# A change to a kernel

A Trainium2 kernel in raw Bass. Each change is traced through the code before it is run; then its result is given, and at the end why.

## The inputs

From the reference program:

~~~python
kernel_name = 'mk_conv_preact_d2_conv_nchw32_a29c12'
~~~

The reference program's inputs, by name, type and shape:

~~~text
x: float32 [16, 32, 256, 256]
L0_conv_w_c1: float32 [8, 32]
L0_conv_w_c2: float32 [128, 8]
L0_conv_weight1: float32 [4, 32, 32, 3, 3]
L0_conv_weight2: float32 [4, 32, 32, 3, 3]
L0_conv_weight3: float32 [4, 32, 32, 3, 3]
L1_conv_weight: float32 [32, 32, 64, 64]
L1_conv_bias: float32 [32, 1, 1]
~~~

## The kernel

This version passes the check below. Parts that the changes do not touch are left out, as marked.

~~~python
import numpy as np
import concourse.bass as bass
from concourse import mybir
from contextlib import ExitStack
P = 128
C = 32
IMG = 256
W2 = IMG + 2
E = 4
TAPS = 9
Q = 4
CHUNK = 2
# ... lines 13 to 20 left out
def constants():
# ... lines 22 to 30 left out
    masks[:, 1] = (q == 0) / WSCALE
    masks[:, 2] = (q >= 2) / (WSCALE * HALF)
    masks[:, 3] = (q <= 1) / (WSCALE * HALF)
# ... lines 34 to 40 stand in the diff
    with ExitStack() as ctx:
        sb = lambda n, s, d=f32: ctx.enter_context(nc.sbuf_tensor(n, s, d))
        ps = lambda n, s, d=f32: ctx.enter_context(nc.psum_tensor(n, s, d))
        sem = lambda n: ctx.enter_context(nc.semaphore(n))
        cst = sb("cst", [P, NCONST])
        same_group, to_group, to_channel, ident = (cst[:, i * P:(i + 1) * P] for i in range(4))
        mask = lambda i: cst[:, 5 * P + i:5 * P + i + 1]
        zero = mask(4)
        x_in = {k: sb(f"x_in_{k}", [P, 6, IMG]) for k in "CAB"}
        st_in = {k: sb(f"st_in_{k}", [P, 4, 512]) for k in "AB"}
        res = {k: sb(f"res_{k}", [P, n, IMG]) for k, n in (("C", 2), ("A", 6), ("B", 6), ("D", 4))}
        out = {k: sb(f"out_{k}", [P, n, IMG]) for k, n in (("C", 2), ("A", 6), ("B", 6), ("D", 4))}
        ring = [{k: sb(f"ring{n}_{k}", [P, 2, SLOTS * CHUNK, W2], f16) for k in "AB"} for n in range(3)]
        xn = sb("xn", [P, CHUNK, IMG])
        ex = [sb(f"ex{n}", [P, E, 6, C]) for n in range(3)]
        mixed = sb("mixed", [P, E, 6, C])
# ... lines 57 to 63 stand in the diff
        alpha = sb("alpha", [P, 3])
        final_scale = sb("final_scale", [P, 1])
        wc1_in = sb("wc1_in", [8, C])
        wc1t = sb("wc1t", [P, 8])
        wc1r = sb("wc1r", [8, P])
        wc2_in = sb("wc2_in", [P, 8])
        wc2t = sb("wc2t", [8, P])
        ones = sb("ones", [P, P])
# ... lines 72 to 78 stand in the diff
        stq = sb("stq", [P, 3])
        norm_next = sb("norm_next", [P, 2])
        norm_now = sb("norm_now", [P, 2])
# ... lines 82 to 86 left out
        mx = sb("mx", [P, C])
        lg = sb("lg", [P, C, E])
        ex_l = sb("ex_l", [P, C, E])
# ... lines 90 to 99 stand in the diff
        first_in = [sem(f"first{i}_in") for i in range(4)]
        loaded, sq_done, mx_done, sc_done, tr_done, ex_done, zeroed, dch, pch, ach, tiny, res_zeroed, rings_zeroed, passed = (
            sem(n) for n in ("loaded", "sq_done", "mx_done", "sc_done", "tr_done", "ex_done", "zeroed",
                             "dch", "pch", "ach", "tiny", "res_zeroed", "rings_zeroed", "passed"))
        x_here = {k: sem(f"x_here_{k}") for k in "CAB"}
        st_here = {k: sem(f"st_here_{k}") for k in "AB"}
        res_here = {k: sem(f"res_here_{k}") for k in "CABD"}
        stored = {k: sem(f"stored_{k}") for k in "CABD"}
        hi_ready = [sem(f"hi{n}_ready") for n in range(3)]
        lo_ready = [sem(f"lo{n}_ready") for n in range(3)]
        b_ready = [sem(f"b{n}_ready") for n in range(3)]
        conv_done = [sem(f"conv{n}_done") for n in range(3)]
        x1_ready, x1_stat, stat_read, bn1_aggr = (sem(n) for n in ("x1_ready", "x1_stat", "stat_read", "bn1_aggr"))
        w_mixed = [sem(f"w{n}_mixed") for n in range(3)]
# ... lines 114 to 122 stand in the diff
        @block.sync
        def _(sp):
            sp.dma_start(cst[:], consts).then_inc(loaded, 16)
            for n in range(3):
                sp.dma_start(stage[:, n, :], experts_d[n].rearrange("e o c h w -> (e o) (c h w)")).then_inc(loaded, 16)
# ... lines 128 to 134 stand in the diff
            xs = lambda s, q: xq[s, q]
            x1q = x1d.rearrange("s (b e) c a w -> s e a c b w", e=2)
            x1s = lambda s, q: x1q[s, q // 2, q % 2]
            xflat = x.rearrange("s c (r h) w -> s (c r) (h w)", r=4)
            def load_x(buf, s, b0, n):
                for q in range(Q):
                    sp.dma_start(x_in[buf][q * C:(q + 1) * C, 0:n, :], xs(s, q)[:, bass.ds(b0, n), :]).then_inc(x_here[buf], 16)
# ... lines 142 to 167 left out
            for half in range(2):
                with sp.Fori(half * S // 2, (half + 1) * S // 2) as s:
                    nxt = sp.snap((s + 1) % S)
                    n0 = sp.snap(s * NCH)
                    sp.wait_ge(turned, s * 8 + 1)
# ... lines 173 to 176 left out
                    with sp.Fori(0, 3) as i:
                        ni = sp.snap(n0 + i * 6)
                        for k, buf in ((0, "A"), (1, "B")):
# ... lines 180 to 182 left out
                            sp.wait_ge(lo_ready[0], ni + (3 * g + 3) + 1)
# ... lines 184 to 187 left out
                    for g, buf in ((7, "A"), (8, "B")):
                        sp.wait_ge(x1_ready, n0 + (3 * g + 1) + 1)
                        store_out(buf, s, 6 * g - 4)
                        sp.wait_ge(lo_ready[0], n0 + (3 * g + 3) + 1)
# ... lines 192 to 201 left out
                    nxt2 = sp.snap((s + 2) % S)
                    sp.wait_ge(stat_read, s * 8 + 8)
                    sp.sem_inc(passed, 1)
# ... lines 205 to 210 left out
                    sp.wait_ge(turned, s * 8 + 9)
                    r0 = sp.snap(s * ROWS - half * (M // 2)) if half else s * ROWS
                    for i, at in ((0, half), (1, 1 - half)):
                        for j in range(ROWS):
                            sp.dma_start(turned_d[bass.ds(r0 + j, 1), i, at].rearrange("a i x -> (a i) x"),
                                         w_cols[i][j * C:(j + 1) * C].rearrange("p x o -> p (x o)")).then_inc(turned_out, 16)
                    sp.wait_ge(x1_ready, n0 + NCH + 1)
# ... lines 218 to 225 stand in the diff
                    sp.wait_ge(x_here[k], 64 * (n * S + 1))
# ... lines 227 to 233 stand in the diff
        def copy_b(engine, n, slot):
            a, b = ring[n]["A"], ring[n]["B"]
            s0 = slot * CHUNK
# ... lines 237 to 249 left out
        def _(pe):
# ... lines 251 to 260 left out
            nc.tensor.matmul(prep_ps[:, 0:8], wc1r[:], cst[0:8, 3 * P:3 * P + 8], start=True, stop=True)
            nc.tensor.matmul(prep_ps2[0:8, 0:P], wc2_in[:], ident, start=True, stop=True).then_inc(tr_done, 1)
            pe.wait_ge(tiny, 2)
            def group_mean(k):
                pe.wait_ge(mean_ready, k + 1)
                nc.tensor.matmul(prep_ps[:, 0:1], same_group, mv[:, 0:1], start=True, stop=True).then_inc(gm_ready, 1)
# ... lines 267 to 273 left out
            def logits(k):
                pe.wait_ge(hid_ready, k + 1)
                nc.tensor.matmul(prep_ps2[:, 0:P], hbs[:], wc2t[:], start=True, stop=True).then_inc(log_ps, 1)
            def conv(n, t, slot, count, first):
                pe.wait_ge(b_ready[n], count + (1 + CREDIT))
                emptied = x1_ready if n == 2 else lo_ready[n + 1]
                pe.wait_ge(emptied, (count if first else count - 1) + 1)
# ... lines 281 to 321 left out
        def _(act):
# ... lines 323 to 330 left out
            def softmax_exp(k):
                act.wait_ge(lg_ready, k + 1)
                nc.scalar.activation(ex_l[:], lg[:], ACT.Exp, scale=1.0 / TEMP).then_inc(exp_ready, 1)
            def b_ring(n, slot, count):
                act.wait_ge(lo_ready[n], count + 1 + 1)
                act.wait_ge(conv_done[n], count - 2 + CREDIT)
                copy_b(nc.scalar.copy, n, slot).then_inc(b_ready[n], 1)
            def hi(n, t, edges, count):
# ... lines 339 to 349 left out
                last.then_inc(hi_ready[n], 1)
# ... lines 351 to 362 left out
            with act.Fori(0, S) as s:
                n0 = act.snap(s * NCH)
                step(n0, 2)
                with act.Fori(0, 4) as i:
                    ni = act.snap(n0 + i * 6)
# ... lines 368 to 374 left out
        def _(dve):
            n_ch = [0]
            def link(ins):
                n_ch[0] += 1
                ins.then_inc(dch, 1)
                dve.wait_ge(dch, n_ch[0])
# ... lines 381 to 387 stand in the diff
            nc.vector.memset(minus_half[:], -0.5)
            link(nc.vector.memset(ones[:], 1.0))
            ones_done = n_ch[0]
            for n in range(3):
                for counter in (conv_done[n], b_ready[n]):
                    dve.sem_inc(counter, CREDIT)
                dve.sem_inc(lo_ready[n], 1)
                dve.sem_inc(w_ready[n], 1)
            for counter in (x1_ready, x1_stat, *stored.values()):
                dve.sem_inc(counter, 1)
            nc.vector.memset(dev[:, 0:1], 0.0).then_inc(zeroed, 1)
            dve.wait_ge(ach, 1)
            link(nc.vector.tensor_scalar(alpha[:], norms[:], 1e-15, None, ALU.max))
            link(nc.vector.tensor_tensor(final_scale[:], alpha[:, 0:1], alpha[:, 1:2], ALU.mult))
            link(nc.vector.scalar_tensor_tensor(final_scale[:], final_scale[:], HALF / WSCALE, alpha[:, 2:3], ALU.mult, ALU.mult))
            link(nc.vector.reciprocal(alpha[:], alpha[:]))
            link(nc.vector.tensor_scalar(alpha[:], alpha[:], WSCALE, None, ALU.mult))
# ... lines 405 to 411 stand in the diff
                    first_stats(k - 2)
                dve.wait_ge(tr_done, k + 1)
# ... lines 414 to 421 left out
            link(nc.vector.tensor_copy(wc1t[:], prep_ps[:, 0:8]))
# ... lines 423 to 426 left out
            link(ins)
            dve.sem_inc(turned_out, 1)
            dve.sem_inc(turned, 1)
            def turn_rising(i):
                cols = bass.ds(i * 16, 16)
                nc.vector.tensor_copy(w_cols[0][:, cols, :], w_rows[:, :, cols].rearrange("p o x -> p x o")).then_inc(turned, 1)
            def turn_falling(i):
                src = w_rows[:, :, M - 16 * i:M - 16 * (i + 1):-1]
                nc.vector.tensor_copy(w_cols[1][:, 16 * i:16 * (i + 1), :], src.rearrange("p o x -> p x o")).then_inc(turned, 1)
            dk = [0]
            def chain(ins, n_before):
                dk[0] += 1
                ins.then_inc(dch, 1)
                dve.wait_ge(dch, n_before + dk[0])
            def take_mean(k, nb):
                dve.sem_inc(passed, 1)
                nc.vector.bn_aggr(mv[:], bn0[:].rearrange("p a b -> p (a b)")).then_inc(mean_ready, 1)
# ... lines 444 to 454 left out
            def take_hidden(k, nb):
                dve.wait_ge(hid_ps, k + 1)
                nc.vector.tensor_scalar(hbs[:], prep_ps[0:8, 0:P], 0.0, None, ALU.max).then_inc(hid_ready, 1)
            def take_logits(k, nb):
                dve.wait_ge(log_ps, k + 1)
                lp = prep_ps2[:, 0:P].rearrange("p (o e) -> p o e", e=E)
                chain(nc.vector.tensor_reduce(mx[:], lp, AX.X, ALU.max), nb)
                nc.vector.tensor_tensor(lg[:], lp, mx[:].unsqueeze(2).to_broadcast([P, C, E]), ALU.subtract
                                        ).then_inc(lg_ready, 1)
            def take_coeff(k, nb):
                dve.wait_ge(exp_ready, k + 1)
                chain(nc.vector.tensor_reduce(den[:], ex_l[:], AX.X, ALU.add), nb)
                chain(nc.vector.reciprocal(rden[:], den[:]), nb)
                nc.vector.tensor_tensor(coeff[:].rearrange("p e o -> p o e"), ex_l[:],
                                        rden[:].unsqueeze(2).to_broadcast([P, C, E]), ALU.mult).then_inc(coeff_ready, 1)
# ... lines 470 to 473 left out
            def lo(n, t, edges, count):
                dve.wait_ge(hi_ready[n], count + 1)
# ... lines 476 to 478 left out
                for b, k, sc in spans(n, edges, base):
                    at = lambda kind: ring[n]["A"][:, kind, slot * CHUNK + b:slot * CHUNK + b + k, 1:1 + IMG]
# ... lines 481 to 485 left out
                last.then_inc(lo_ready[n], 1)
            def x1(t, buf, at_block, uses, bn_slot, count):
# ... lines 488 to 530 left out
            with dve.Fori(0, S) as s:
# ... lines 532 to 570 left out
                dve.sem_inc(passed, 1)
                chain(nc.vector.bn_aggr(mv1_now[:], bn1[:].rearrange("p a b -> p (a b)")), nb)
                nc.vector.tensor_copy(mv1[:, bass.ds(s, 1), :].rearrange("p a b -> p (a b)"), mv1_now[:]).then_inc(bn1_aggr, 1)
                dve.wait_ge(bn1_aggr, k1)
                assert dk[0] == per_sample
        @block.gpsimd
        def _(pool):
# ... lines 578 to 586 left out
            def norms_of(k, pb):
                pool.wait_ge(stq_ready, k + 1)
                pool.sem_inc(passed, 1)
# ... lines 590 to 595 left out
                pool.sem_inc(passed, 1)
            pk = [0]
            def link(ins, before):
                pk[0] += 1
                ins.then_inc(pch, 1)
                pool.wait_ge(pch, before + pk[0])
                pool.sem_inc(passed, 1)
            def weights(n, k, pb):
# ... lines 604 to 610 left out
                pool.sem_inc(passed, 1)
            def normalise(t, buf, at_block, here, count, pb):
                if here is not None:
                    pool.wait_ge(x_here[buf], here)
                pool.wait_ge(lo_ready[0], count + 1)
                pool.wait_ge(conv_done[0], count - 2 + CREDIT)
                pool.wait_ge(b_ready[0], count - 1 + CREDIT)
                pool.sem_inc(passed, 1)
                s0 = (t % SLOTS) * CHUNK
                hi, lo = (ring[0]["A"][:, k, s0:s0 + CHUNK, 1:1 + IMG] for k in range(2))
                if t == NCH - 1:
                    nc.gpsimd.memset(ring[0]["A"][:, 0, s0:s0 + CHUNK, :].rearrange("p a b -> p (a b)").bitcast(f32), 0.0).then_inc(hi_ready[0], 1)
                    nc.gpsimd.memset(ring[0]["A"][:, 1, s0:s0 + CHUNK, :].rearrange("p a b -> p (a b)").bitcast(f32), 0.0).then_inc(lo_ready[0], 1)
                    return
                src = x_in[buf][:, at_block:at_block + CHUNK, :]
                nc.gpsimd.tensor_scalar(hi, src, norm_now[:, 0:1], norm_now[:, 1:2], ALU.mult, ALU.add).then_inc(hi_ready[0], 1)
                link(nc.gpsimd.tensor_scalar(xn[:], src, norm_now[:, 0:1], norm_now[:, 1:2], ALU.mult, ALU.add), pb)
                pool.wait_ge(hi_ready[0], count + 1)
                nc.gpsimd.tensor_tensor(lo, xn[:], hi, ALU.subtract).then_inc(lo_ready[0], 1)
            def start(k, count, here, pb):
                pool.wait_ge(lo_ready[0], count + 1)
                pool.sem_inc(passed, 1)
                link(nc.gpsimd.tensor_scalar(norm_now[:], norm_next[:], 1.0, None, ALU.mult), pb)
                for n in range(3):
                    normalise(n, "C", 2 * n, here if n == 0 else None, count + n, pb)
                    pool.wait_ge(coeff_ready, k)
                    pool.wait_ge(w_ready[n], k)
                    pool.sem_inc(passed, 1)
# ... lines 639 to 665 left out
M = 64
KY = 16
def spectral_constants():
# ... lines 669 to 671 left out
    c, s = c65[:, :M], s65[:, :M]
# ... lines 673 to 676 left out
    by_pair = np.concatenate([np.arange(0, IMG, 2), np.arange(1, IMG, 2)])
    i = np.arange(M // 2)
    ky = np.stack([i, np.where(i, M - i, M // 2)], 1).reshape(-1)
    back_h = np.concatenate([c.T[ky], s.T[ky]], 0)[:, by_pair]
    back_w = np.concatenate([(c + s).T, (c - s).T], 0) / (IMG * IMG)
# ... lines 682 to 685 left out
MW2 = 2 * (M + 1)
NH = M + 1
WAVE = 256.0
XSCALE = 64.0
OFF_W, OFF_BACK = 2 * NH, 2 * NH + 4 * MW2
OFF_GROUP = OFF_BACK + 2 * IMG
OFF_PICK = OFF_GROUP + P
NSPEC = OFF_PICK + C
ROWS = 4
ROWS = 4
def load_weights(engine, turned_d, k, t, wt, here):
    rows = turned_d[ROWS * k + t]
    if k or t:
        engine.dma_start(wt[:, t, :], rows.rearrange("a h i x -> (a h i) x")).then_inc(here, 16)
        return
    engine.dma_start(wt[0:2 * C, t, :], rows[0].rearrange("h i x -> (h i) x")).then_inc(here, 16)
# ... lines 702 to 708 stand in the diff
    with ExitStack() as ctx:
# ... lines 710 to 721 stand in the diff
        root = sb("root", [P, S])
        var = sb("var", [P, S])
        expo = sb("expo", [P, S])
        ones = sb("ones", [P, P])
        spread = sb("spread", [P, 2, S, C])
        norm = sb("norm", [P, 2, S, C])
        scale_now = [sb(f"scale_now{i}", [P, C]) for i in range(2)]
# ... lines 729 to 735 stand in the diff
        y_mid = sb("y_mid", [P, 2, C])
        fs = [sb(f"fs{i}", [P, 2, 2, 4, NS, M]) for i in range(2)]
        f_mid = sb("f_mid", [C, P])
# ... lines 739 to 749 stand in the diff
        block = ctx.enter_context(nc.Block())
        xv = x1d.rearrange("s p c a w -> s p c (a w)")
# ... lines 752 to 763 stand in the diff
            def store(half, q, last_n):
                sp.wait_ge(f_ready, last_n + 3)
                for m in range(2):
# ... lines 767 to 769 left out
            def sample(s, n, q=None):
                for g in range(8):
                    sp.wait_ge(lo_ready, 2 * n + (2 * (8 + g - NX) + 2))
                    load(s, g)
                    if isinstance(s, int) and s == 1:
# ... lines 775 to 777 left out
            def some_weights(g):
                load_weights(sp, turned_d, g // 4, g % 4, wt[g // 4], w_here)
            for k in range(1, NS):
                sample(k, (k - 1) * 8)
            with sp.Fori(0, S // NS - 1) as q:
                for k in range(NS):
                    sample(sp.snap(q * NS + (NS + k)), sp.snap(q * (NS * 8) + (NS + k - 1) * 8), None if k else q)
            store(0, S // NS - 1, (S - 1) * 8 + 3)
            store(1, S // NS - 1, (S - 1) * 8 + 7)
            for b in range(NX):
                sp.wait_ge(x_here[b], 16 * 2 * S)
            for half in range(2):
                sp.wait_ge(f_out[half], 64 * (S // NS) + 1)
            sp.wait_ge(mid_out, 16 * S + 1)
# ... lines 792 to 798 stand in the diff
            pe.wait_ge(sp_ready, 1)
            nc.tensor.matmul(bs[0][:, 0:S * C], ones[:], spread[:, 0].rearrange("p s c -> p (s c)"), start=True, stop=True)
            nc.tensor.matmul(bs[1][:, 0:S * C], ones[:], spread[:, 1].rearrange("p s c -> p (s c)"), start=True, stop=True).then_inc(pw, 1)
            def over_h(g, n):
# ... lines 803 to 808 stand in the diff
                        for a in range(2):
                            cols = slice(a * IMG + wc * P, a * IMG + (wc + 1) * P)
# ... lines 811 to 813 left out
                last.then_inc(y_ps, 1)
            def over_w(g, n):
                buf = g % 2
                pe.wait_ge(y_ready, n + 3)
                pe.wait_ge(f_ready, n + 1)
# ... lines 819 to 821 left out
                                            part_w(cs, wc), start=(k == 0), stop=(k == 3))
                last.then_inc(f_ps, 1)
# ... lines 824 to 829 stand in the diff
            def two(n, g, ahead=True):
                over_h(g + 1, n + 1)
# ... lines 832 to 836 left out
            with pe.Fori(0, S - 1) as s:
                with pe.Fori(0, 2) as i:
                    n = pe.snap(s * 8 + i * 4)
                    two(n, 0)
                    two(pe.snap(n + 2), 2)
                middle(s)
# ... lines 843 to 845 left out
            middle(S - 1)
        @block.vector
        def _(dve):
            k = [0]
            def link(ins):
                k[0] += 1
                ins.then_inc(dch, 1)
# ... lines 853 to 864 stand in the diff
            dve.wait_ge(pw, 1)
            link(nc.vector.tensor_copy(gm[:, 0], bs[0][:, 0:S]))
            link(nc.vector.tensor_tensor(dev[:], mv[:, :, 0], gm[:, 0], ALU.subtract))
            link(nc.vector.tensor_tensor(dev[:], dev[:], dev[:], ALU.mult))
            nc.vector.tensor_tensor(var[:], dev[:], mv[:, :, 1], ALU.add).then_inc(prep, 1)
            dve.wait_ge(pw, 2)
            link(nc.vector.tensor_scalar(dev[:], bs[1][:, 0:S], EPS, None, ALU.add))
            link(nc.vector.tensor_tensor(raw[:], gm[:, 0], gm[:, 0], ALU.mult))
            nc.vector.tensor_tensor(raw[:], raw[:], dev[:], ALU.add).then_inc(prep, 1)
            dve.wait_ge(pch, 2)
            link(nc.vector.tensor_tensor(gm[:, 1], gm[:, 1], raw[:], ALU.mult))
            link(nc.vector.tensor_tensor(gm[:, 1], gm[:, 1], root[:], ALU.mult))
            link(nc.vector.tensor_scalar(gm[:, 1], gm[:, 1], 1.0 / (XSCALE * WAVE), None, ALU.mult))
            link(nc.vector.tensor_scalar(gm[:, 0], root[:], XSCALE, None, ALU.mult))
# ... lines 879 to 881 left out
            nc.vector.tensor_tensor(spread[:, 1], bc(1), pb, ALU.mult).then_inc(sp_ready, 1)
            dve.wait_ge(pw, 3)
            link(nc.vector.tensor_copy(norm[:, 0].rearrange("p s c -> p (s c)"), bs[0][:, 0:S * C]))
            link(nc.vector.tensor_copy(norm[:, 1].rearrange("p s c -> p (s c)"), bs[1][:, 0:S * C]))
# ... lines 886 to 890 left out
            last.then_inc(norm_ready, 1)
            def take_scale(s, even):
                nc.vector.tensor_copy(scale_now[even][:], norm[:, 0, bass.ds(s, 1), :].rearrange("p a c -> p (a c)")).then_inc(now_ready, 1)
                dve.wait_ge(now_ready, s + 1)
            def lo(g, j, n, even):
                dve.wait_ge(hi_ready, n * 2 + (j + 1))
                part = lambda t: t[:, 2 * j:2 * j + 2, :].rearrange("p c w -> p (c w)")
                ch = 4 * g + 2 * j
                nc.vector.scalar_tensor_tensor(part(xl[g % NX]), part(xt[g % NX]), scale_now[even][:, ch:ch + 1], part(xh[g % NX]),
                                               ALU.mult, ALU.subtract).then_inc(lo_ready, 1)
            def take_y(g, n, s):
# ... lines 902 to 911 stand in the diff
            def sample(s, even, last):
                snap = (lambda v: v) if isinstance(s, int) else dve.snap
                n0 = snap(s * 8)
                for g in range(8):
                    if g == 2 and not last:
                        take_scale(snap(s + 1), 1 - even)
# ... lines 918 to 921 left out
            dve.wait_ge(norm_ready, 1)
# ... lines 923 to 926 left out
            with dve.Fori(0, S // 2 - 1) as pair:
                for even in range(2):
                    sample(dve.snap(pair * 2 + even), even, False)
# ... lines 930 to 932 left out
        def _(pool):
            pool.wait_ge(prep, 2)
            nc.gpsimd.tensor_tensor(gm[:, 1], dev[:], expo[:], ALU.pow).then_inc(pch, 1)
            nc.gpsimd.tensor_tensor(root[:], raw[:], expo[:], ALU.pow).then_inc(pch, 1)
        @block.scalar
        def _(act):
            def hi(g, n, use, even):
                act.wait_ge(x_here[g % NX], use * 16)
                act.wait_ge(y_ps, n + 1)
                for j in range(2):
                    part = lambda t: t[:, 2 * j:2 * j + 2, :].rearrange("p c w -> p (c w)")
# ... lines 944 to 949 stand in the diff
                    act.wait_ge(f_out[half], q * 64 + 1)
                act.wait_ge(f_ps, n + 3)
                rs = lambda sign: rs_now[:, sign, g:g + 1]
                made = b2[buf][:, 0:MW2].rearrange("p (t n) -> p t n", t=2)
                nc.scalar.activation(fs[half][:, 0, :, k, e, :], made[:, :, 0:M], ACT.Copy, scale=rs(0))
                nc.scalar.activation(fs[half][:, 1, 0, k, e, :], made[:, 0, M:0:-1], ACT.Copy, scale=rs(0))
                nc.scalar.activation(fs[half][:, 1, 1, k, e, :], made[:, 1, M:0:-1], ACT.Copy, scale=rs(1)).then_inc(f_ready, 1)
            def sample(s, q, e, last):
                snap = (lambda v: v) if isinstance(s, int) else act.snap
                nc.scalar.copy(rs_mid[:], gm[:, 1, bass.ds(s, 1)])
                nc.scalar.copy(rs_now[:].rearrange("p t g -> p t (g)"), rsq[:, :, bass.ds(s, 1), :].rearrange("p t s g -> p t (s g)")
                               ).then_inc(rs_ready, 1)
                act.wait_ge(rs_ready, s + 1)
                n0 = snap(s * 8)
                even = e % 2
                for g in range(9):
                    if g == 5 and not last:
                        act.wait_ge(now_ready, s + 2)
                    if g < 5 or g < 8 and not last:
# ... lines 969 to 974 stand in the diff
                                     bs[0][0:C, 0:MW2].rearrange("c (t n) -> c t n", t=2)[:, :, 0:M], ACT.Copy,
                                     scale=rs_mid[0:C]).then_inc(mid_ready, 1)
                act.wait_ge(mid_ready, s + 2)
                act.dma_start(fm_d[s], f_mid[:]).then_inc(mid_out, 16)
            act.wait_ge(norm_ready, 1)
            act.wait_ge(now_ready, 1)
            for g in range(3):
                hi(g, g, 1, 0)
            with act.Fori(0, S // NS - 1) as q:
                for e in range(NS):
                    sample(act.snap(q * NS + e), q, e, False)
            for e in range(NS):
                sample(S - NS + e, S // NS - 1, e, e == NS - 1)
def build_mix(nc, f_d, fm_d, turned_d, t_d, wt, back, bias_bc, spec, bias, S):
# ... lines 989 to 991 left out
    NCK = M // 2 // T
    XQ = 16
    NQ = M // XQ
    with ExitStack() as ctx:
        sb = lambda n, s: ctx.enter_context(nc.sbuf_tensor("m_" + n, s, f32))
        ps = lambda n, s: ctx.enter_context(nc.psum_tensor("m_" + n, s, f32))
        sem = lambda n: ctx.enter_context(nc.semaphore("m_" + n))
        ft = sb("ft", [P, M, T, 2, S])
        f_raw = [sb(f"f_raw{i}", [P, T, S, M]) for i in range(2)]
        to = [sb(f"to{i}", [P, C, M]) for i in range(2)]
        half_is = sb("half_is", [P, 2])
        bank = [ps(f"bank{i}", [P, XQ, T * C]) for i in range(2)]
        f_here = [sem(f"f_here{i}") for i in range(2)]
        w_here = [sem(f"w_here{i}") for i in range(2)]
        gone = [sem(f"gone{i}") for i in range(2)]
        ft_dve, ft_act, made, taken_dve, taken_act, masks, consts_here = (
            sem(n) for n in ("ft_dve", "ft_act", "made", "taken_dve", "taken_act", "masks", "consts_here"))
# ... lines 1009 to 1011 left out
        def _(sp):
            def load_modes(k):
                own = 0 if k else 1
                for part in range(2 * own):
                    for g, modes in ((0, f_d[part, 0, :, 0]), (1, fm_d[:, :, part * M:(part + 1) * M].rearrange("b i x -> i b x"))):
                        p = slice((2 * part + g) * C, (2 * part + g + 1) * C)
                        sp.dma_start(f_raw[k % 2][p, 0], modes).then_inc(f_here[k % 2], 16)
                sp.dma_start(f_raw[k % 2][:, own:T].rearrange("p t b x -> p (t b x)"),
                             f_d[:, :, :, T * k + own:T * k + T].rearrange("a h i r b x -> (a h i) (r b x)")).then_inc(f_here[k % 2], 16)
            def store(k):
                sp.wait_ge(taken_dve, (k + 1) * NQ)
                sp.wait_ge(taken_act, (k + 1) * NQ)
                sp.dma_start(t_d[T * k:T * k + T].rearrange("t g b o x -> (t g b) (o x)"), to[k % 2][:].rearrange("p o x -> p (o x)")
                             ).then_inc(gone[k % 2], 16)
            for k in range(NCK):
# ... lines 1027 to 1030 left out
                if k >= 2:
                    sp.wait_ge(made, (k - 1) * NQ)
# ... lines 1033 to 1035 left out
                if k == 3:
                    sp.dma_start(back[:], spec[:, OFF_BACK:OFF_BACK + 2 * IMG]).then_inc(consts_here, 16)
                    sp.dma_start(bias_bc[:], bias.rearrange("c a b -> (a b) c").to_broadcast([P, C])).then_inc(consts_here, 16)
# ... lines 1039 to 1041 left out
            for i in range(2):
                sp.wait_ge(gone[i], 16 * (NCK // 2))
        @block.tensor
        def _(pe):
            for n in steps:
# ... lines 1047 to 1059 left out
                last.then_inc(made, 1)
        def quarter(n):
            return slice(n % NQ * XQ, (n % NQ + 1) * XQ)
        def modes(engine, g, n, multiply):
# ... lines 1064 to 1067 left out
        def take(engine, copy, rows, n, taken):
            k = n // NQ
            engine.wait_ge(made, n + 1)
            if k >= 2 and n % NQ == 0:
                engine.wait_ge(gone[k % 2], 16 * (k // 2))
            for t in rows:
                p = slice(t * 2 * S, (t + 1) * 2 * S)
                last = copy(to[k % 2][p, :, quarter(n)], bank[n % 2][p, :, t * C:(t + 1) * C].rearrange("p x o -> p o x"))
            last.then_inc(taken, 1)
        @block.vector
        def _(dve):
            multiply = lambda o, i, m: nc.vector.tensor_scalar(o, i, m, None, ALU.mult)
            dve.wait_ge(masks, 1)
            for n in range(NQ):
                modes(dve, 0, n, multiply).then_inc(ft_dve, 1)
            for n in steps:
                take(dve, nc.vector.tensor_copy, (0, 1), n, taken_dve)
                if n + NQ in steps:
                    modes(dve, 0, n + NQ, multiply).then_inc(ft_dve, 1)
        @block.scalar
        def _(act):
            multiply = lambda o, i, m: nc.scalar.activation(o, i, ACT.Copy, scale=m)
            act.wait_ge(masks, 1)
            for n in range(NQ):
                modes(act, 1, n, multiply).then_inc(ft_act, 1)
            for n in steps:
                take(act, nc.scalar.copy, (2, 3), n, taken_act)
                if n + NQ in steps:
                    modes(act, 1, n + NQ, multiply).then_inc(ft_act, 1)
        @block.gpsimd
        def _(pool):
            for i in range(4):
# ... lines 1100 to 1106 stand in the diff
    O_PS, O_READY, ONE = 2, 4, 1
    with ExitStack() as ctx:
        sb = lambda n, s: ctx.enter_context(nc.sbuf_tensor("i_" + n, s, f32))
        ps = lambda n, s: ctx.enter_context(nc.psum_tensor("i_" + n, s, f32))
        sem = lambda n: ctx.enter_context(nc.semaphore("i_" + n))
        back_h, back_w = back[:, 0:IMG], back[:, IMG:2 * IMG]
# ... lines 1113 to 1119 stand in the diff
        zeroed, u_ps, u_ready, o_ps, o_ready = (sem(n) for n in ("zeroed", "u_ps", "u_ready", "o_ps", "o_ready"))
        t_here = sem("t_here")
        t2_ready = [sem(f"t2_ready{i}") for i in range(2)]
        x_here = [sem(f"x_here{i}") for i in range(NB)]
        gone = [sem(f"gone{i}") for i in range(NB)]
        block = ctx.enter_context(nc.Block())
        xv = x1d.rearrange("s p c a w -> s p c (a w)")
        ov = out_d.rearrange("s c (p a) w -> s p c (a w)", p=P)
        tv = t_d.rearrange("r g s o x -> s (r g) o x")
# ... lines 1129 to 1151 stand in the diff
            for b in range(NB):
                sp.wait_ge(gone[b], 16 * 2 * S + ONE)
            sp.wait_ge(t_here, 32 * (S + 1))
        @block.tensor
        def _(pe):
            def over_ky(c, n):
                if n is not None:
                    pe.wait_ge(u_ready, n - 1 + ONE)
                nc.tensor.matmul(ub[c % 2][:, 0:IMG], t2[c // 16][:, c % 16, :], back_h, start=True, stop=True).then_inc(u_ps, 1)
            pe.wait_ge(t2_ready[0], 3)
            over_ky(0, None)
            with pe.Fori(0, S) as s:
                n0 = pe.snap(s * C)
                for c in range(C):
# ... lines 1166 to 1172 left out
                    for a in range(2):
                        last = nc.tensor.matmul(ob[c % 4][:, a * IMG:(a + 1) * IMG], u[c % 2][:, a * P:(a + 1) * P], back_w,
                                                start=True, stop=True)
                    last.then_inc(o_ps, 1)
        def spread(engine, copy, diagonal, h, half, k, used):
            engine.wait_ge(u_ps, used + ONE)
            cs = slice(8 * half, 8 * half + 8)
            ins = copy(t2[h][diagonal * M:(diagonal + 1) * M, cs, diagonal * M:(diagonal + 1) * M], tt[h * M:(h + 1) * M, cs])
            if half:
                ins.then_inc(t2_ready[h], 1)
        def spread_next(engine, copy, diagonal, c, n0, s):
            if c == 20:
                engine.wait_ge(t_here, s * 32 + 64)
            for at, h, half, used in ((20, 0, 0, 16), (24, 0, 1, 16), (28, 1, 0, 24), (31, 1, 1, 32)):
                if c == at:
                    spread(engine, copy, diagonal, h, half, s, n0 + used)
        @block.scalar
        def _(act):
            def sample(s, n0):
                for c in range(C):
                    act.wait_ge(u_ps, n0 + (c + 1) + ONE)
                    act.wait_ge(o_ps, n0 + (c - 1) + O_PS)
                    nc.scalar.copy(u[c % 2][:], ub[c % 2][:, 0:IMG]).then_inc(u_ready, 1)
                    spread_next(act, nc.scalar.copy, 0, c, n0, s)
            act.wait_ge(zeroed, 1)
            act.wait_ge(t_here, 32)
            for h in range(2):
                nc.scalar.copy(t2[h][0:M, :, 0:M], tt[h * M:(h + 1) * M]).then_inc(t2_ready[h], 1)
            with act.Fori(0, S) as s:
                sample(s, act.snap(s * C))
        @block.vector
        def _(dve):
            for counter, n in ((o_ps, O_PS), (o_ready, O_READY), *((v, ONE) for v in (u_ready, u_ps, *gone, *t2_ready))):
                dve.sem_inc(counter, n)
# ... lines 1207 to 1209 left out
            dve.wait_ge(t_here, 32)
            for h in range(2):
                nc.vector.tensor_copy(t2[h][M:P, :, M:P], tt[h * M:(h + 1) * M]).then_inc(t2_ready[h], 1)
            with dve.Fori(0, S) as s:
                n0 = dve.snap(s * C)
                for c in range(C):
                    g = c // 4
                    b = g % NB
                    if c % 4 == 0:
# ... lines 1219 to 1244 stand in the diff
    import concourse.bacc as bacc
    from concourse.bass_utils import run_bass_kernel_spmd
    nc = bacc.Bacc("TRN2", target_bir_lowering=False, num_devices=1)
    arrays = {f"in_{name}": np.ascontiguousarray(inputs[name]) for name in _INS}
    arrays["consts"] = constants()
    arrays["spec"] = spectral_constants()
# ... lines 1251 to 1255 left out
~~~

## The check

Each version is built for the chip and then run in the instruction-level simulator with its race detector on. The run must end, and the outputs must be finite and agree with the reference within bounds. A version can fail by a data race, a semaphore race, a deadlock, NaN or inf, wrong values, a read of memory that it has not written, or a refusal by the build. The simulator fills memory that was never written with NaN and refuses most reads of bytes that still belong to an earlier tile.

## Change 1, to the kernel above

~~~diff
--- before.py
+++ after.py
@@ -34,7 +34,7 @@
     groupq = (cq[:, None] // 2 == cq[None, :] // 2) / 8.0
     return np.concatenate([same_group, to_group, to_channel, ident, groupq, masks], axis=1).astype(np.float32)
 NCONST = 5 * P + 8
-def build_convs(nc, x, w_c1, w_c2, w1, w2, w3, mode_w, turned_d, consts, x1d, stats1_d, S):
+def build_convs(nc, x, w_c1, w_c2, w1, w2, w3, mode_w, turned_d, consts, spec, x1d, mv1, spec_sb, images, S):
     f32, f16 = mybir.dt.float32, mybir.dt.float16
     ALU, ACT, AX = mybir.AluOpType, mybir.ActivationFunctionType, mybir.AxisListType
     experts_d = [w1, w2, w3]
@@ -57,7 +57,7 @@
         w_now = [sb(f"w_now{n}", [P, 2, MW], f16) for n in range(3)]
         w_next = [sb(f"w_next{n}", [P, 2, MW], f16) for n in range(3)]
         stage = sb("stage", [P, 3, C * TAPS])
-        taps = sb("taps", [P, 3, 3, 5, C])
+        taps = spec_sb.rearrange("p (n x y c) -> p n x y c", n=3, x=3, y=5)
         sumsq = sb("sumsq", [P, 3])
         maxsq = sb("maxsq", [P, 3])
         norms = sb("norms", [P, 3])
@@ -72,7 +72,6 @@
         bn0 = sb("bn0", [P, 32, 6])
         bn1 = sb("bn1", [P, NCH, 6])
         mv = sb("mv", [P, 2])
-        mv1 = sb("mv1", [P, S, 2])
         mv1_now = sb("mv1_now", [P, 2])
         dev = sb("dev", [P, 2])
         me = sb("me", [P, 2])
@@ -90,10 +89,11 @@
         den = sb("den", [P, C])
         rden = sb("rden", [P, C])
         coeff = sb("coeff", [P, E, C])
-        first = sb("first", [P, 8, 512 * 4])
-        spare = first[:].rearrange("p a b -> p (a b)")
+        low = sb("low", [P, 4, 512 * 4])
+        first = lambda k: (low, images)[k // 4][:, k % 4]
+        spare = low[:].rearrange("p a b -> p (a b)")
         w_rows = spare[:, 0:C * (M + 1)].rearrange("p (o x) -> p o x", o=C)
-        w_cols = [spare[:, 2048 * (2 + i):2048 * (3 + i)].rearrange("p (x o) -> p x o", o=C) for i in range(2)]
+        w_cols = [spare[:, 2048 * (2 + i) - 1024:2048 * (3 + i) - 1024].rearrange("p (x o) -> p x o", o=C) for i in range(2)]
         bank = [[ps(f"bank{n}{i}", [P, 512]) for i in range(2)] for n in range(3)]
         prep_ps = ps("prep_ps", [P, 512])
         prep_ps2 = ps("prep_ps2", [P, 512])
@@ -114,9 +114,9 @@
         w_ready = [sem(f"w{n}_ready") for n in range(3)]
         rows_here, turned, turned_out = (sem(n) for n in ("rows_here", "turned", "turned_out"))
         mean_ready, gm_ready, e_ready, stq_ps, stq_ready, gap_ready, hid_ps, hid_ready, log_ps, lg_ready, exp_ready, \
-            coeff_ready, stored_stats = (
+            coeff_ready, next_here = (
                 sem(n) for n in ("mean_ready", "gm_ready", "e_ready", "stq_ps", "stq_ready", "gap_ready", "hid_ps",
-                                 "hid_ready", "log_ps", "lg_ready", "exp_ready", "coeff_ready", "stored_stats"))
+                                 "hid_ready", "log_ps", "lg_ready", "exp_ready", "coeff_ready", "next_here"))
         block = ctx.enter_context(nc.Block())
         def rows(t, s, r0, n):
             return t[s, :, bass.ds(r0, n, 4) if not isinstance(r0, int) else slice(r0, r0 + 4 * (n - 1) + 1, 4), :]
@@ -128,7 +128,7 @@
             sp.dma_start(wc1_in[:], w_c1).then_inc(loaded, 16)
             sp.dma_start(wc2_in[:], w_c2).then_inc(loaded, 16)
             for i in range(4):
-                sp.dma_start(first[:, 2 * i:2 * i + 2, :],
+                sp.dma_start((low, images)[i // 2][:, 2 * (i % 2):2 * (i % 2) + 2, :],
                              x[0].rearrange("c (r h) w -> (c r) (h w)", r=4)
                              [:, 4096 * i:4096 * (i + 1)].rearrange("p (a b) -> p a b", a=2)).then_inc(first_in[i], 16)
             xq = x.rearrange("s c (b q) w -> s q c b w", q=Q)
@@ -218,8 +218,9 @@
                     for q in range(Q):
                         b, n = edge(q)[1]
                         sp.dma_start(shifted(x1s, s, q, 62 + b, n), out["D"][q * C:(q + 1) * C, b:b + n, :]).then_inc(stored["D"], 16)
-            sp.wait_ge(bn1_aggr, S)
-            sp.dma_start(stats1_d, mv1[:]).then_inc(stored_stats, 16)
+            sp.dma_start(spec_sb[:, 0:NSPEC], spec).then_inc(next_here, 16)
+            for g in range(4):
+                sp.dma_start(images[:, g], x1d[0, :, 4 * g:4 * g + 4].rearrange("p c a w -> p (c a w)")).then_inc(next_here, 16)
             for k, n in (("C", 1), ("A", 5), ("B", 5), ("D", 1)):
                 sp.wait_ge(stored[k], 64 * n * S + 1)
                 if k != "D":
@@ -227,7 +228,7 @@
                 sp.wait_ge(res_here[k], 64 * (n * S + (k != "D")))
                 if k in "AB":
                     sp.wait_ge(st_here[k], 16 * (4 * S + 1))
-            sp.wait_ge(stored_stats, 16)
+            sp.wait_ge(next_here, 80)
             sp.wait_ge(turned_out, 128 * S + 1)
         def taps_view(m, n, dx):
             return taps[:, n, dx, 1 - m:5 - m, :]
@@ -381,7 +382,7 @@
             nc.vector.memset(res["C"][:], 0.0)
             nc.vector.memset(res["D"][:], 0.0).then_inc(res_zeroed, 1)
             dve.wait_ge(res_zeroed, 1)
-            link(nc.vector.memset(taps[:], 0.0))
+            link(nc.vector.memset(spec_sb, 0.0))
             dve.wait_ge(loaded, 6 * 16)
             for n in range(3):
                 nc.vector.tensor_copy(taps[:, n, :, 1:4, :], stage[:, n, :].rearrange("p (c y x) -> p x y c", y=3, x=3))
@@ -405,7 +406,7 @@
             def first_stats(k):
                 if k % 8 == 0:
                     dve.wait_ge(first_in[k // 8], 16)
-                return nc.vector.bn_stats(bn0[:, k, :], first[:, k // 4, (k % 4) * 512:(k % 4 + 1) * 512])
+                return nc.vector.bn_stats(bn0[:, k, :], first(k // 4)[:, (k % 4) * 512:(k % 4 + 1) * 512])
             for k in range(18):
                 n, m, dx = k // 6, (k // 3) % 2, k % 3
                 if k >= 2:
@@ -702,7 +703,7 @@
     for h in range(2):
         engine.dma_start(wt[(2 + h) * C:(3 + h) * C, t, :], rows[1, 1 - h]).then_inc(here, 16)
 W_DMAS = 16 * ROWS
-def build_forward(nc, x1d, stats_d, spec, f_d, fm_d, turned_d, wt, S):
+def build_forward(nc, x1d, mv, cst, images, f_d, fm_d, turned_d, wt, S):
     f32, f16 = mybir.dt.float32, mybir.dt.float16
     ALU, ACT = mybir.AluOpType, mybir.ActivationFunctionType
     NX, NS = 4, 2
@@ -710,12 +711,10 @@
         sb = lambda n, s, d=f32: ctx.enter_context(nc.sbuf_tensor("f_" + n, s, d))
         ps = lambda n, s: ctx.enter_context(nc.psum_tensor("f_" + n, s, f32))
         sem = lambda n: ctx.enter_context(nc.semaphore("f_" + n))
-        cst = sb("cst", [P, NSPEC])
         part_w = lambda cs, wc: cst[:, OFF_W + (2 * cs + wc) * MW2:OFF_W + (2 * cs + wc + 1) * MW2]
         groupq = cst[:, OFF_GROUP:OFF_GROUP + P]
         pick = cst[:, OFF_PICK:OFF_PICK + C]
         wave = sb("wave", [P, 2, 2, NH], f16)
-        mv = sb("mv", [P, S, 2])
         gm = sb("gm", [P, 2, S])
         dev = sb("dev", [P, S])
         raw = sb("raw", [P, S])
@@ -729,7 +728,7 @@
         rsq = sb("rsq", [P, 2, S, C // 4])
         rs_now = sb("rs_now", [P, 2, C // 4])
         rs_mid = sb("rs_mid", [P, 1])
-        xt = [sb(f"xt{i}", [P, 4, 2 * IMG]) for i in range(NX)]
+        xt = [images[:, i].rearrange("p (c w) -> p c w", c=4) for i in range(NX)]
         xh = [sb(f"xh{i}", [P, 4, 2 * IMG], f16) for i in range(NX)]
         xl = [sb(f"xl{i}", [P, 4, 2 * IMG], f16) for i in range(NX)]
         y = [sb(f"y{i}", [P, 2, 2, 4, M // 2]) for i in range(2)]
@@ -739,11 +738,11 @@
         b1 = [ps(f"b1{i}", [P, 2, 512]) for i in range(2)]
         b2 = [ps(f"b2{i}", [P, 512]) for i in range(2)]
         bs = [ps(f"bs{i}", [P, 512]) for i in range(2)]
-        here, pch, dch, pw, sp_ready, now_ready, prep, norm_ready, rs_ready = (
-            sem(n) for n in ("here", "pch", "dch", "pw", "sp_ready", "now_ready", "prep", "norm_ready", "rs_ready"))
+        pch, dch, pw, sp_ready, now_ready, prep, norm_ready, rs_ready = (
+            sem(n) for n in ("pch", "dch", "pw", "sp_ready", "now_ready", "prep", "norm_ready", "rs_ready"))
         x_here = [sem(f"x_here{i}") for i in range(NX)]
-        hi_ready, lo_ready, y_ps, y_ready, f_ps, f_ready = (
-            sem(n) for n in ("hi_ready", "lo_ready", "y_ps", "y_ready", "f_ps", "f_ready"))
+        hi_ready, lo_ready, y_ps, y_ready, mid_taken, f_ps, f_ready = (
+            sem(n) for n in ("hi_ready", "lo_ready", "y_ps", "y_ready", "mid_taken", "f_ps", "f_ready"))
         f_out = [sem(f"f_out{i}") for i in range(2)]
         mid_ps, mid_ready, mid_out, w_here = (
             sem(n) for n in ("mid_ps", "mid_ready", "mid_out", "w_here"))
@@ -752,12 +751,10 @@
         fv = f_d.rearrange("t m (g c) r (q s) x -> m t q c r g (s x)", c=4, s=NS)
         @block.sync
         def _(sp):
-            sp.dma_start(cst[:], spec).then_inc(here, 16)
-            sp.dma_start(mv[:], stats_d).then_inc(here, 16)
             def load(s, g):
-                sp.dma_start(xt[g % NX][:], xv[s, :, 4 * g:4 * g + 4, :]).then_inc(x_here[g % NX], 16)
+                sp.dma_start(xt[g % NX], xv[s, :, 4 * g:4 * g + 4, :]).then_inc(x_here[g % NX], 16)
             for g in range(NX):
-                load(0, g)
+                sp.sem_inc(x_here[g], 16)
             for g in range(NX, 8):
                 sp.wait_ge(lo_ready, 2 * (g - NX) + 2)
                 load(0, g)
@@ -792,7 +789,6 @@
             sp.wait_ge(w_here, 2 * W_DMAS + 32)
         @block.tensor
         def _(pe):
-            pe.wait_ge(here, 32)
             nc.tensor.matmul(bs[0][:, 0:S], groupq, mv[:, :, 0], start=True, stop=True).then_inc(pw, 1)
             pe.wait_ge(prep, 1)
             nc.tensor.matmul(bs[1][:, 0:S], groupq, var[:], start=True, stop=True).then_inc(pw, 1)
@@ -803,6 +799,7 @@
                 buf, xb = g % 2, g % NX
                 pe.wait_ge(lo_ready, n * 2 + 2)
                 pe.wait_ge(y_ready, n + 1)
+                pe.wait_ge(mid_taken, n + 1)
                 for c in range(4):
                     for wc in range(2):
                         dst = b1[buf][:, wc, c * NH:(c + 1) * NH]
@@ -824,6 +821,7 @@
             pe.wait_ge(norm_ready, 1)
             def middle(s):
                 pe.wait_ge(mid_ready, s + 1)
+                pe.wait_ge(mid_taken, s * 8 + 10)
                 for wc in range(2):
                     last = nc.tensor.matmul(bs[0][0:C, 0:MW2], y_mid[:, wc, :], part_w(0, wc), start=(wc == 0), stop=(wc == 1))
                 last.then_inc(mid_ps, 1)
@@ -853,12 +851,11 @@
                 dve.wait_ge(dch, k[0])
             for counter in (*f_out, mid_ps, mid_ready, mid_out):
                 dve.sem_inc(counter, 1)
-            for counter in (f_ps, f_ready, y_ready):
+            for counter in (f_ps, f_ready, y_ready, mid_taken):
                 dve.sem_inc(counter, 2)
             dve.sem_inc(y_ps, NX)
             nc.vector.memset(ones[:], 1.0)
             link(nc.vector.memset(expo[:], -0.5))
-            dve.wait_ge(here, 32)
             along = cst[:, 0:2 * NH].rearrange("p (a k) -> p a k", a=2)
             link(nc.vector.tensor_copy(wave[:, 0], along))
             nc.vector.tensor_tensor(wave[:, 1], along, wave[:, 0], ALU.subtract)
@@ -902,10 +899,7 @@
                 buf = g % 2
                 dve.wait_ge(y_ps, n + 1 + NX)
                 dve.wait_ge(f_ps, n + 1)
-                if g == 0:
-                    dve.wait_ge(mid_ps, s + 1)
                 made = b1[buf][:, :, 0:4 * NH].rearrange("p x (c k) -> p x c k", c=4)
-                nc.vector.tensor_copy(y_mid[:, :, 4 * g:4 * g + 4], made[:, :, :, NH - 1])
                 for wc in range(2):
                     last = nc.vector.tensor_copy(y[buf][:, wc], made[:, wc, :, 0:M].rearrange("p c (t k) -> p t c k", t=2))
                 last.then_inc(y_ready, 1)
@@ -944,6 +938,12 @@
                     ch = 4 * g + 2 * j
                     nc.scalar.activation(part(xh[g % NX]), part(xt[g % NX]), ACT.Copy, scale=scale_now[even][:, ch:ch + 1]
                                          ).then_inc(hi_ready, 1)
+            def take_mid(g, n, s):
+                act.wait_ge(y_ready, n + 3)
+                if g == 0:
+                    act.wait_ge(mid_ps, s + 1)
+                made = b1[g % 2][:, :, 0:4 * NH].rearrange("p x (c k) -> p x c k", c=4)
+                nc.scalar.copy(y_mid[:, :, 4 * g:4 * g + 4], made[:, :, :, NH - 1]).then_inc(mid_taken, 1)
             def take_f(g, n, q, e):
                 buf, half, k = g % 2, g // 4, g % 4
                 if k == 0 and e == 0:
@@ -969,6 +969,8 @@
                         hi((g + 3) % 8, n0 + (g + 3), s * 2 + ((g + 3) // 4 + 1), even if g < 5 else 1 - even)
                     if g:
                         take_f(g - 1, n0 + (g - 1), q, e)
+                    if g < 8:
+                        take_mid(g, n0 + g, s)
                 act.wait_ge(mid_ps, s + 2)
                 act.wait_ge(mid_out, s * 16 + 1)
                 nc.scalar.activation(f_mid[:].rearrange("c (t n) -> c t n", t=2),
@@ -1100,7 +1102,7 @@
                 for g in range(2):
                     last = nc.gpsimd.memset(half_is[i * C:(i + 1) * C, g:g + 1], 1.0 if i % 2 == g else 0.0)
             last.then_inc(masks, 1)
-def build_inverse(nc, t_d, x1d, back, bias_bc, out_d, S):
+def build_inverse(nc, t_d, x1d, back, bias_bc, images, out_d, S):
     f32 = mybir.dt.float32
     ALU = mybir.AluOpType
     NB = 4
@@ -1113,7 +1115,9 @@
         t2 = [sb(f"t2{i}", [P, 16, P]) for i in range(2)]
         tt = sb("tt", [P, 16, M])
         u = [sb(f"u{i}", [P, IMG]) for i in range(2)]
-        xt = [sb(f"xt{i}", [P, 4, 2 * IMG]) for i in range(NB)]
+        xt = [images[:, i].rearrange("p (c w) -> p c w", c=4) for i in range(NB)]
+        channel = lambda c: (c + C // 2) % C
+        sample_of = lambda s: S - 1 - s if isinstance(s, int) else s * -1 + (S - 1)
         ot = [sb(f"ot{i}", [P, 4, 2 * IMG]) for i in range(NB)]
         ub = [ps(f"ub{i}", [P, 512]) for i in range(2)]
         ob = [ps(f"ob{i}", [P, 512]) for i in range(4)]
@@ -1129,23 +1133,26 @@
         @block.sync
         def _(sp):
             def load_t(s):
+                at = s if isinstance(s, int) else sp.snap(s)
                 for h in range(2):
-                    sp.dma_start(tt[h * M:(h + 1) * M], tv[s, :, 16 * h:16 * h + 16, :]).then_inc(t_here, 16)
-            load_t(0)
+                    k = channel(16 * h)
+                    sp.dma_start(tt[h * M:(h + 1) * M], tv[at, :, k:k + 16, :]).then_inc(t_here, 16)
+            load_t(sample_of(0))
             for g in range(NB):
-                sp.dma_start(xt[g][:], xv[0, :, 4 * g:4 * g + 4, :]).then_inc(x_here[g], 16)
+                sp.sem_inc(x_here[g], 16)
             def sample(s, n0, last):
+                now = sample_of(s) if last else sp.snap(sample_of(s))
                 for g in range(8):
                     if g == 1:
                         sp.wait_ge(t2_ready[1], 2 * S + 1 if last else sp.snap(s * 2 + 3))
-                        load_t(0 if last else sp.snap(s + 1))
+                        load_t(0 if last else sample_of(s + 1))
                     sp.wait_ge(o_ready, n0 + (4 * g + 4 + O_READY))
-                    sp.dma_start(ov[s, :, 4 * g:4 * g + 4, :], ot[g % NB][:]).then_inc(gone[g % NB], 16)
+                    k = channel(4 * g)
+                    sp.dma_start(ov[now, :, k:k + 4, :], ot[g % NB][:]).then_inc(gone[g % NB], 16)
                     if last and g >= 8 - NB:
                         continue
-                    at = s if g < 8 - NB else sp.snap(s + 1)
-                    k = 4 * ((g + NB) % 8)
-                    sp.dma_start(xt[g % NB][:], xv[at, :, k:k + 4, :]).then_inc(x_here[g % NB], 16)
+                    at = now if g < 8 - NB else sp.snap(sample_of(s + 1))
+                    sp.dma_start(xt[g % NB], xv[at, :, 4 * g:4 * g + 4, :]).then_inc(x_here[g % NB], 16)
             with sp.Fori(0, S - 1) as s:
                 sample(s, sp.snap(s * C), False)
             sample(S - 1, (S - 1) * C, True)
@@ -1219,26 +1226,27 @@
                         dve.wait_ge(x_here[b], s * 32 + (g // NB) * 16 + 16)
                         dve.wait_ge(gone[b], s * 32 + (g // NB) * 16 + ONE)
                     dve.wait_ge(o_ps, n0 + (c + 1) + O_PS)
-                    nc.vector.scalar_tensor_tensor(ot[b][:, c % 4, :], ob[c % 4][:], bias_bc[:, c:c + 1], xt[b][:, c % 4, :],
+                    nc.vector.scalar_tensor_tensor(ot[b][:, c % 4, :], ob[c % 4][:], bias_bc[:, channel(c):channel(c) + 1], xt[b][:, c % 4, :],
                                                    ALU.add, ALU.add).then_inc(o_ready, 1)
                     spread_next(dve, nc.vector.tensor_copy, 1, c, n0, s)
 def build(nc, x, w_c1, w_c2, weight1, weight2, weight3, mode_w, bias, consts, spec, out):
     f32, S = mybir.dt.float32, x.shape[0]
     scratch = lambda name, shape: nc.dram_tensor(name, shape, f32, kind="Internal").ap()
     x1 = scratch("x1", [S, P, C, 2, IMG])
-    x1_stats = scratch("x1_stats", [P, S, 2])
     modes, middle = scratch("modes", [2, 2, C, M // 2, S, M]), scratch("middle", [S, C, 2 * M])
     mixed_modes = scratch("mixed_modes", [M // 2, 2, S, C, M])
     turned = scratch("turned", [M // 2, 2, 2, C, M * C])
-    build_convs(nc, x, w_c1, w_c2, weight1, weight2, weight3, mode_w, turned, consts, x1, x1_stats, S)
     with ExitStack() as ctx:
         sb = lambda name, shape: ctx.enter_context(nc.sbuf_tensor(name, shape, f32))
+        images = sb("images", [P, 4, 8 * IMG])
+        mv1, cst = sb("x1_mv", [P, S, 2]), sb("spectral", [P, 45 * C])[:]
+        build_convs(nc, x, w_c1, w_c2, weight1, weight2, weight3, mode_w, turned, consts, spec, x1, mv1, cst, images, S)
         back, bias_bc = sb("i_back", [P, 2 * IMG]), sb("i_bias_bc", [P, C])
         with ExitStack() as inner:
             wt = [inner.enter_context(nc.sbuf_tensor(f"m_wt{i}", [P, ROWS, M * C], f32)) for i in range(2)]
-            build_forward(nc, x1, x1_stats, spec, modes, middle, turned, wt, S)
+            build_forward(nc, x1, mv1, cst, images, modes, middle, turned, wt, S)
             build_mix(nc, modes, middle, turned, mixed_modes, wt, back, bias_bc, spec, bias, S)
-        build_inverse(nc, mixed_modes, x1, back, bias_bc, out, S)
+        build_inverse(nc, mixed_modes, x1, back, bias_bc, images, out, S)
 _INS = ["x", "L0_conv_w_c1", "L0_conv_w_c2", "L0_conv_weight1", "L0_conv_weight2", "L0_conv_weight3",
         "L1_conv_weight", "L1_conv_bias"]
 def kernel(**inputs):
~~~

### Trace

1. Hunks in order.
 - build_convs signature gains `spec, mv1, spec_sb, images` and loses `stats1_d`.
 - `taps` becomes a view of `spec_sb`; the local `mv1` goes.
 - `first` splits into `low` and `images`; `w_cols` moves down 1024 elements.
 - Semaphore `stored_stats` becomes `next_here`.
 - The SP tail drops the `bn1_aggr` wait and the stats store; it loads `spec_sb` and four image blocks.
 - The memset covers `spec_sb`; `first_stats` indexes through `first(k // 4)`.
 - Forward: `cst`, `mv` and `xt` come from outside, `here` goes, `x_here` is raised by `sem_inc`, the `y_mid` copy moves from Vector to Scalar with the new semaphore `mid_taken`.
 - Inverse: samples run backwards, channels rotate by 16, `xt` aliases `images`.
 - build: three shared tensors, the stats scratch removed.

2. Shapes. `taps` needs 3·3·5·32 = 1440 columns; `spectral` has 45·32 = 1440. NSPEC: NH = 65, MW2 = 130, OFF_BACK = 130+520 = 650, OFF_GROUP = 1162, OFF_PICK = 1290, NSPEC = 1322, so the load fits. `low` has 8192 elements; `w_rows` takes 0..2080, `w_cols[0]` 3072..5120, `w_cols[1]` 5120..7168. These are disjoint and inside `low`. `first(k // 4)` for k up to 31 gives blocks 0..7, and the four input DMAs fill blocks 2i and 2i+1 of the same order.

3. Space. In the convs, 64 KiB of `first` becomes 32 KiB `low` plus 32 KiB `images`; `taps` and `mv1` keep their size. The largest growth is in mix. `T*2*S` rows with t = 0..3 give T = 4, S = 16. Weights 64 KiB, `ft` 32, `f_raw` 32, `to` 16, `back` 2, `images` 32, spectral 5.6: about 184 KiB, against about 208 usable. No refusal there.

4. Can the load of `spec_sb` overtake a read of `taps`? The printed reads go through `taps_view(m, n, dx)`, whose indices match the 18 preparation steps `n, m, dx = k // 6, (k // 3) % 2, k % 3`, each followed by `dve.wait_ge(tr_done, k + 1)`. Mixing has its own buffers `ex` and `mixed`. The lines of `weights` are left out, so a direct use of `taps` there is not visible. SP reaches the load after `sp.wait_ge(x1_ready, n0 + NCH + 1)` of the last sample, which Vector satisfies long after its eighteenth `tr_done` wait. On the printed lines the order holds.

5. Does the image load read `x1d[0]` before it has landed? It is issued before the final `stored[k]` waits, and the Trainium skill (DMA page) says two DMAs on a queue are not ordered. Sample 0 is fifteen samples back. The presets `*stored.values()` and the tail total `64 * n * S + 1` show that output buffers are gated per reuse; the exact waits of `x1` are left out. Reuse of C, A, B and D in samples 1..15 needs sample 0's stores complete, and Vector's `x1_ready` carries that to SP. The suspicion would matter only for sample 15, which is not read.

6. Old data in `images`: the last `bn_stats` reads of blocks 4..7 are in Vector's preparation, ahead of its `x1_ready` increments. Five DMAs give 80, and `sp.wait_ge(next_here, 80)` matches before the block ends. `mv1` is written each sample and Vector itself runs `dve.wait_ge(bn1_aggr, k1)`, so the removed SP wait protects only the removed store.

7. Forward start. PE reads `groupq` and `mv` with no wait; both were complete in the earlier block, whose end already orders buffer reuse. `x_here[g]` gets 16 by `sem_inc`, and `hi(g, g, 1, 0)` waits 16. Slot g's next DMA waits `lo_ready`, after that consumption, so no wait can be met by the wrong increment. Total per slot: 16 + 16·(2S−1) = 32S, equal to `16 * 2 * S`. Layout: `p c a w -> p (c a w)` and the view `(c w)` with c = 4, w = 512 agree with `xv`.

8. `mid_taken`, preset 2. `over_h(n)` reuses `b1[n % 2]` and so needs `take_mid(n-2)`: the value is then 2 + (n−1) = n+1, exactly the wait. n = 0 and 1 pass on the preset; n = 2 waits 3, the first `take_mid`. `middle(s)` waits 8s+10 = 2 + 8(s+1), all eight groups. Last: 130 at s = 15, reached since `if g < 8` runs in the last sample too.

9. Bank conflict between Scalar and Vector on `b1`? `act.wait_ge(y_ready, n + 3)` with preset 2 means `take_y(n)` has finished, and its increment is on the second copy of a FIFO engine. PE is kept out by `mid_taken`. PE meanwhile writes the other `b1`. Scalar may read PSUM, and source `made[:, :, :, NH-1]` and destination are both [128, 2, 4] fp32. Scalar's first increment follows `y_ready` from Vector, hence follows the preset.

10. Deadlock? At step n Scalar runs `hi(n+3)`, `take_f(n-1)`, `take_mid(n)`. `hi(n+3)` needs `over_h(n-1)`; `take_f(n-1)` needs `over_w(n-1)`, behind `over_h(n)`, which needs `take_mid(n-2)`, earlier on Scalar. `take_mid(n)` needs `take_y(n)`: `over_h(n)` and, by `f_ps n+1`, `over_w(n-2)`, both met. Vector's `lo` placement is left out, but at step n `hi` through n+3 is already issued. The sample border: PE issues `over_h(8s+8)` before `middle(s)`; it needs 8s+9, `take_mid(8s+6)`, available. Scalar then waits `mid_ps s+2`, fed by `middle(s)`, which needs `take_mid(8s+7)`, already run at g = 7. No cycle.

11. `y_mid` reuse: group 0 of the next sample waits `mid_ps, s + 1`, i.e. the previous `middle` has read it. The Vector wait that vanished guarded only the moved copy.

12. Inverse. Forward leaves sample 15, channels 16..31, in slots 0..3; mix does not name `images`. The inverse starts with `sample_of(0)` = 15 and `channel(0)` = 16, so position group 0 is channels 16..19 in slot 0: a match. After group g, for g < 4 the next use is position g+4, channels (4g+32) mod 32 = 4g, sample `now`; for g ≥ 4 it is position g−4, channels 4g, next sample. Both equal the coded `4 * g`. Middle trip s = 7: now = 8, next 7. Last: now = 0, loads for g ≥ 4 skipped.

13. `tt` halves load `channel(0)` = 16 and `channel(16)` = 0; bias and `ov` use the same rotation, and no slice crosses 32. `x_here` 16 comes from `sem_inc`, and later DMAs wait on `o_ready`. `s * -1 + (S - 1)` is snapped before indexing; its range 1..15 is legal. Whether the builder handles a factor of −1 is not shown.

14. Weighing. No fault was followed to failure. Remaining risk: unseen readers of `taps`, and the negative register factor. The riskiest new access is Scalar's read of `b1` beside Vector and PE, closed by `act.wait_ge(y_ready, n + 3)` and `pe.wait_ge(mid_taken, n + 1)`. The forecast is a pass.

Verdict before the run: it passes the check (chance of passing: 83 in 100).

### Result

The version passed the check. It also gave the right result on a Trainium2 chip.

## Why change 1 passed

A near version failed with a data race:

~~~text
PsumBankConflict: PSUM bank conflict (core 0): Activation READ(f_b10) and the earlier DVE READ(f_b10) both use PSUM bank 0, partitions 0-31, and nothing orders them: the earlier instruction is DVE instruction #3246 and engine Activation is only synchronized with DVE instructions through #3241.
Prior Instruction I-5305 : DVE TensorCopy wait:S[f_f_ps]>=R[DVE_tmp_5302] out=[dt.float32@f_y0_set:[[512, 128], [1, 256]]] in=[dt.float32@f_b10_set:[[1024, 128], [32, 2], [65, 4], [1, 32]]] 
[cut]
~~~

From that version to this one:

~~~diff
--- before.py
+++ after.py
@@ -940,5 +940,5 @@
                                          ).then_inc(hi_ready, 1)
             def take_mid(g, n, s):
-                act.wait_ge(y_ps, n + 1 + NX)
+                act.wait_ge(y_ready, n + 3)
                 if g == 0:
                     act.wait_ge(mid_ps, s + 1)
@@ -968,8 +968,8 @@
                     if g < 5 or g < 8 and not last:
                         hi((g + 3) % 8, n0 + (g + 3), s * 2 + ((g + 3) // 4 + 1), even if g < 5 else 1 - even)
+                    if g:
+                        take_f(g - 1, n0 + (g - 1), q, e)
                     if g < 8:
                         take_mid(g, n0 + g, s)
-                    if g:
-                        take_f(g - 1, n0 + (g - 1), q, e)
                 act.wait_ge(mid_ps, s + 2)
                 act.wait_ge(mid_out, s * 16 + 1)
~~~

The most fragile move is the copy of column `NH - 1` out of `b1`, now done by Scalar in `take_mid` while Vector's `take_y` reads the same banks. The deciding rule is the skill's PSUM page: two engines on one bank and quadrant at once collide, reads against reads included.

The line that keeps it right is `act.wait_ge(y_ready, n + 3)`. `y_ready` is preset to 2 and raised only by the last copy of `take_y`, so n + 3 means that `take_y(n)` has finished. On the other side, `pe.wait_ge(mid_taken, n + 1)` keeps TensorE off that `b1` until `take_mid(n-2)` is done.

The near version waited on `y_ps, n + 1 + NX` instead, which shows only that the matmuls of `over_h(n)` are complete. Vector's `take_y(n)` waits for that too, so nothing ordered the two engines' reads. The other difference, the swapped order of `take_f(n-1)` and `take_mid(n)`, does not order them either: `take_f(n-1)` waits for `over_w(n-1)`, which shows only that `take_y(n-1)` has finished. The message reports an Activation read of `f_b10` against DVE instruction #3246, with Activation synchronized with DVE only through #3241. The prior instruction, I-5305, writes `f_y0_set` and reads `f_b10_set`: the first copy of `take_y`. The Activation instruction is not printed, but `take_mid` holds the only Scalar read of `b1` in this block. On a chip such a collision raises `PSUM_COLLISION` and can return wrong data; the near version there: not run.

The trace in hindsight. The forecast was right. Step 9 decided it: it asked for the Scalar and Vector conflict on `b1` and closed it with the `y_ready` wait, which is the line the near version lacked. Steps 8 and 10 recount correctly: `take_mid(n-2)` gives n + 1, and the last `middle` waits 130. Steps 4, 5, 6 and 10 rest partly on left-out lines: other readers of `taps`, the store waits, the later `first_stats` calls (16 to 31) and the placement of Vector's `lo`. The pass settles step 13's doubt: the builder takes `s * -1 + (S - 1)`. It shows no failure from the other doubts in these runs.

To carry over. When a PSUM read moves to a second engine beside a reader that stays, check that one of the two readers is proved to have finished before the other reads, not only that the matmul has: reads of one bank and quadrant by two engines at once collide.
